# A change to a kernel

A Trainium2 kernel in raw Bass for eight cores. Each change is traced through the code before it is run; then its result is given, and at the end why.

## The inputs

From the reference program:

~~~python
kernel_name = 'mk_seq_preln_d1_jaxref_1024_0ae786'
def setup_inputs(seed: int = 0):
    np.random.seed(seed)
    _w = jnp.asarray
    def _L0_attn_setup():
        import jax, jax.numpy as jnp
        import numpy as np
        DIMS = 1024
        STATE = 2 * DIMS
        EPS = 1e-08
        def _rmsnorm(v, scale):
            d = v.shape[-1]
            n = jnp.sqrt(jnp.sum(v * v, axis=-1, keepdims=True)) * d ** (-0.5)
            return scale * v / (n + EPS)
        key = jax.random.key(seed)
        ks = jax.random.split(key, 5)
        x = jax.random.normal(ks[0], (4, 2048, DIMS), dtype=jnp.float32)
        ls_scale = jnp.ones((DIMS // 2,), dtype=jnp.float32)
        rs_scale = jnp.ones((DIMS // 2,), dtype=jnp.float32)
        split_scale = jnp.full((DIMS,), 0.1, dtype=jnp.float32)
        sk = (1.0 / DIMS) ** 0.5
        Wk = jax.random.uniform(ks[1], (DIMS, STATE), jnp.float32, -sk, sk)
        Wugg = jax.random.uniform(ks[2], (DIMS, 3 * STATE), jnp.float32, -sk, sk)
        so = (1.0 / STATE) ** 0.5
        Wout = jax.random.uniform(ks[3], (STATE, DIMS), jnp.float32, -so, so)
        return {'x': x, 'ls_scale': ls_scale, 'rs_scale': rs_scale, 'split_scale': split_scale, 'Wk': Wk, 'Wugg': Wugg, 'Wout': Wout}
    _L0_attn_in = _L0_attn_setup()
    def _L0_ffn_setup():
        import jax, jax.numpy as jnp
        import numpy as np
        D_MODEL, D_FF, N_EXPERTS, TOP_K = (1024, 4096, 4, 2)
        B, S = (4, 2048)
        key = jax.random.key(seed)
        ks = jax.random.split(key, 7)
        s_r = 1.0 / np.sqrt(D_MODEL)
        s_f = 1.0 / np.sqrt(D_FF)
        return {'x': jax.random.normal(ks[0], (B, S, D_MODEL), dtype=jnp.float32), 'Wr': jax.random.uniform(ks[1], (D_MODEL, N_EXPERTS), jnp.float32, -s_r, s_r), 'br': jnp.zeros((N_EXPERTS,), jnp.float32), 'W1': jax.random.uniform(ks[2], (N_EXPERTS, D_MODEL, D_FF), jnp.float32, -s_r, s_r), 'b1': jax.random.uniform(ks[3], (N_EXPERTS, D_FF), jnp.float32, -s_r, s_r), 'W2': jax.random.uniform(ks[4], (N_EXPERTS, D_FF, D_MODEL), jnp.float32, -s_f, s_f), 'b2': jax.random.uniform(ks[5], (N_EXPERTS, D_MODEL), jnp.float32, -s_f, s_f)}
    _L0_ffn_in = _L0_ffn_setup()
    _d = {
        "L0_attn_x": _L0_attn_in["x"],
        "L0_attn_ls_scale": _L0_attn_in["ls_scale"],
        "L0_attn_rs_scale": _L0_attn_in["rs_scale"],
        "L0_attn_split_scale": _L0_attn_in["split_scale"],
        "L0_attn_Wk": _L0_attn_in["Wk"],
        "L0_attn_Wugg": _L0_attn_in["Wugg"],
        "L0_attn_Wout": _L0_attn_in["Wout"],
        "L0_ffn_Wr": _L0_ffn_in["Wr"],
        "L0_ffn_br": _L0_ffn_in["br"],
        "L0_ffn_W1": _L0_ffn_in["W1"],
        "L0_ffn_b1": _L0_ffn_in["b1"],
        "L0_ffn_W2": _L0_ffn_in["W2"],
        "L0_ffn_b2": _L0_ffn_in["b2"],
    }
    _x0 = _d["L0_attn_x"]
    _d["L0_attn_x"] = jax.random.normal(jax.random.fold_in(jax.random.key(seed), 1), (8, 4096, 1024), dtype=_x0.dtype)
    del _x0
    return _d
~~~

## The kernel

This version passes the check below. Parts that the changes do not touch are left out, as marked.

~~~python
import contextlib
import numpy as np
import concourse.bass as bass
import concourse.mybir as mybir
from concourse.bass_utils import run_bass_kernel_spmd
F32 = mybir.dt.float32
BF16 = mybir.dt.bfloat16
I32 = mybir.dt.int32
AF = mybir.ActivationFunctionType
ALU = mybir.AluOpType
AX = mybir.AxisListType
D = 1024
S = 4096
STN = 2048
DFF = 4096
NE = 4
T = 512
MT = 4
KC = 8
NG = 4
NCH = S // T
NT = S // 128
JF = 32
NFULL = 2 * S // T - NE + 1
NMORE = NE - 1
NB = NFULL + NE + NMORE
CAP = S + T
NSLOT = NE * CAP
PAD = S
# ... lines 30 to 41 stand in the diff
FIRST = 3
JPOS = 12
JEXP = 8
def block_order():
# ... lines 46 to 49 left out
ORDER = block_order()
NQ = NFULL + NMORE
def entry(b):
    kind, k = ORDER[b]
    return k if kind == "full" else NQ + k
def unit_order():
    units = []
    for g in range(NG):
        if g in (0, NG - 1):
            units += [(g, c, jj) for c in range(NCH) for jj in range(4)]
# ... lines 60 to 62 left out
UNITS = unit_order()
NU = len(UNITS)
LAST = {(g, jj): i for i, (g, c, jj) in enumerate(UNITS)}
def tensor_order():
    seq = []
    for i, (g, c, jj) in enumerate(UNITS):
# ... lines 69 to 74 stand in the diff
        seq += out_order(t)
    return seq + [("R", NCH - 1)]
def out_order(t):
# ... lines 78 to 80 left out
def bank_order(seq):
    bank, before, last, n = {}, {}, {}, 0
    for what in seq:
        for w in {"P": range(4), "R": range(1)}.get(what[0], ()):
            key = what + (w,)
            if what[0] == "R":
                b = 5
            else:
                n = (n + 1) % (6 if what[1] < NU - 32 else 5)
                b = n
            bank[key] = b
            before[key] = last.get(b)
            last[b] = key
    return bank, before
SEQ = tensor_order()
BANK, BEFORE = bank_order(SEQ)
class Own:
    def __init__(self, eng, sem):
        self.eng, self.sem, self.n, self.at = eng, sem, {}, None
# ... lines 100 to 108 stand in the diff
def build_program():
    nc = bass.Bass("TRN2", target_bir_lowering=False)
    x_in = nc.dram_tensor("x_in", [S, D], F32, kind="ExternalInput").ap()
    ls_in = nc.dram_tensor("ls_scale", [512], F32, kind="ExternalInput").ap()
    rs_in = nc.dram_tensor("rs_scale", [512], F32, kind="ExternalInput").ap()
    sp_in = nc.dram_tensor("split_scale", [D], F32, kind="ExternalInput").ap()
    wk_in = nc.dram_tensor("Wk", [D, STN], F32, kind="ExternalInput").ap()
    wugg_in = nc.dram_tensor("Wugg", [D, 3 * STN], F32, kind="ExternalInput").ap()
    wout_in = nc.dram_tensor("Wout", [STN, D], F32, kind="ExternalInput").ap()
    wr_in = nc.dram_tensor("Wr", [D, NE], F32, kind="ExternalInput").ap()
    br_in = nc.dram_tensor("br", [NE], F32, kind="ExternalInput").ap()
    w1_in = nc.dram_tensor("W1", [NE, D, DFF], F32, kind="ExternalInput").ap()
    b1_in = nc.dram_tensor("b1", [NE, DFF], F32, kind="ExternalInput").ap()
    w2_in = nc.dram_tensor("W2", [NE, DFF, D], F32, kind="ExternalInput").ap()
    b2_in = nc.dram_tensor("b2", [NE, D], F32, kind="ExternalInput").ap()
# ... lines 124 to 130 stand in the diff
    y_t = y_out.rearrange("(t p) d -> t p d", p=128)
    xn2_t = sxn2.rearrange("(t p) d -> t p d", p=128)
    wk_p = wk_in.rearrange("(k p) c -> p k c", p=128)
    wugg_p = wugg_in.rearrange("(k p) (w jc) -> p k w jc", p=128, w=3)
    wout_p = wout_in.rearrange("(k p) c -> p k c", p=128)
    w1_p = w1_in.rearrange("e (k p) c -> e p k c", p=128)
    w2_p = w2_in.rearrange("e (g j p) (h c) -> e h g p j c", j=8, p=128, c=512)
    with contextlib.ExitStack() as stack:
# ... lines 139 to 142 left out
        sc_sb = E(nc.sbuf_tensor("sc_sb", [128, KC], F32))
        cst = E(nc.sbuf_tensor("cst", [128, 2], F32))
        brb = E(nc.sbuf_tensor("brb", [128, NE], F32))
# ... lines 146 to 155 left out
        g8 = E(nc.sbuf_tensor("g8", [128, MT, 2], F32))
# ... lines 157 to 159 left out
        nm8 = E(nc.sbuf_tensor("nm8", [128, MT, 2], F32))
# ... lines 161 to 163 left out
        brd = E(nc.sbuf_tensor("brd", [128, NE], F32))
# ... lines 165 to 203 left out
        b1s = E(nc.sbuf_tensor("b1s", [128, 128], F32))
# ... lines 205 to 207 left out
        A = phase_a.enter_context
        xnT = A(nc.sbuf_tensor("xnT", [128, NCH, KC, T], BF16))
        wa = A(nc.sbuf_tensor("wa", [128, 4, KC, 4, 128], BF16))
        ktile = A(nc.sbuf_tensor("ktile", [128, 2, T + 1], F32))
        ut = A(nc.sbuf_tensor("ut", [128, 2, T], F32))
        hneg = A(nc.sbuf_tensor("hneg", [128, 2, T], F32))
        gob = A(nc.sbuf_tensor("gob", [128, 2, T], BF16))
        ost = A(nc.sbuf_tensor("ost", [128, 4, T], BF16))
        early = contextlib.ExitStack()
        xl = early.enter_context(nc.sbuf_tensor("xl", [128, 8, D], F32))
        xn1 = early.enter_context(nc.sbuf_tensor("xn1", [128, 8, D], BF16))
        idf = early.enter_context(nc.sbuf_tensor("idf", [128, 128], F32))
        b1v = early.enter_context(nc.sbuf_tensor("b1v", [128, 128], F32))
        iii = early.enter_context(nc.sbuf_tensor("iii", [128, 128], I32))
        tini = early.enter_context(nc.sbuf_tensor("tini", [128, NSLOT // 128, 2], I32))
        lsrs = early.enter_context(nc.sbuf_tensor("lsrs", [128, 2, KC], F32))
        early.close()
        late = contextlib.ExitStack()
        wout = late.enter_context(nc.sbuf_tensor("wout", [128, 16, D], BF16))
        wrd = late.enter_context(nc.sbuf_tensor("wrd", [128, NE - 1, D], F32))
        xr = late.enter_context(nc.sbuf_tensor("xr", [128, MT, D], F32))
        om0 = late.enter_context(nc.sbuf_tensor("om0", [128, 16, T], BF16))
# ... lines 230 to 236 left out
        xT = E(nc.sbuf_tensor("xT", [128, KC, T], BF16))
# ... lines 238 to 241 left out
        h1 = E(nc.sbuf_tensor("h1", [128, JF, T], BF16))
# ... lines 243 to 245 left out
        ring_j = E(nc.sbuf_tensor("ring_j", [128, 4096], BF16))
        ring = ([ring_x[:, i, :] for i in range(4)] + [ring_a[:, i, :] for i in range(4)]
                + [ring_s[:, 0:4096], ring_o[:, 0, :], ring_o[:, 1, :], ring_w[:, 0:4096], ring_j[:]])
# ... lines 249 to 255 stand in the diff
            if i < 8:
                gp.dma_start(out=sW1[e, i], in_=w1_p[e][:, :, i * 512:(i + 1) * 512]).then_inc(sem[f"cv{e}"], 16)
            else:
                h, g = (i - 8) // 4, (i - 8) % 4
                gp.dma_start(out=sW2[e, i - 8], in_=w2_p[e, h, g]).then_inc(sem[f"cv{e}"], 16)
        def sync_program(sp):
# ... lines 262 to 267 stand in the diff
            c = sem["l_c"]
            sp.dma_start(allow_slow_non_contiguous=True, out=lsrs[:, 0, 0:4],
                         in_=ls_in.rearrange("(a p) -> p a", p=128)).then_inc(c, 16)
            sp.dma_start(allow_slow_non_contiguous=True, out=lsrs[:, 0, 4:8],
                         in_=rs_in.rearrange("(a p) -> p a", p=128)).then_inc(c, 16)
# ... lines 273 to 285 stand in the diff
                sp.wait_ge(sem["l_tini"], 16)
                sp.wait_ge(sem["p_b1"], 1)
                sp.dma_start(out=xr[:].rearrange("p m d -> p (m d)"),
                             in_=wr_in.rearrange("d e -> (d e)")[None, :].broadcast_to([128, D * NE])
                             ).then_inc(sem["l_wrb"], 16)
            def store_outs(i):
                g, c, jj = UNITS[i]
# ... lines 293 to 304 stand in the diff
                        if 16 <= t < NT:
# ... lines 306 to 315 stand in the diff
                             in_=b2_in[e][None, :].broadcast_to([128, D])).then_inc(sem["l_b2"], 16)
            def load_piece(b, i, e):
                n = 16 * b + i
                if n >= R:
                    wait_piece_used(sp, n - R)
                elif n < 8:
                    sp.wait_ge(sem["p_a"], 4 * NU)
                elif n == 9:
                    sp.wait_ge(sem["p_o"], 4 * (NCH - 1))
                elif n == 11:
                    sp.wait_ge(sem["v_dot"], NT)
                elif n == 12:
                    sp.wait_ge(sem["a_hi"], NT)
                    for k in range(2):
                        sp.wait_ge(sem[f"st_h{k}"], 16 * NT // 2)
                src = sW1[e, i] if i < 8 else sW2[e, i - 8]
                sp.dma_start(out=ring[n % R], in_=src.rearrange("p k c -> p (k c)")
                             ).then_inc(sem[f"l_r{n % R}"], 16)
            def block_weights(b):
                kind, k = ORDER[b]
                if b >= 2:
                    sp.wait_ge(sem["a_ge"], JF * (b - 1))
                    sp.wait_ge(sem["v_b2"], MT * (b - 1))
                if kind == "end":
                    expert_weights(b, k)
                    return
                with sp.register(f"e{b}") as r:
                    sp.reg_load(r, schi[0:1, k:k + 1])
                    for e in range(NE if b > 0 else NE - 1):
                        with sp.If_eq(r, e):
                            expert_weights(b, e)
            def expert_weights(b, e):
                sp.wait_ge(sem[f"cv{e}"], 16 * 16)
# ... lines 349 to 351 left out
            each_block(sp, block_weights)
        def each_block(eng, body):
            body(0)
            eng.wait_ge(sem["v_sched"], 1)
# ... lines 356 to 377 left out
        def gpsimd_program(gp):
            row_end = gp.to_reg(S - 1)
            first_end = gp.to_reg(T * (FIRST + 1) - 1)
# ... lines 381 to 385 left out
            gp.iota(kt[:], pattern=[[0, NE], [T, 8]], base=T, channel_multiplier=0,
                    allow_small_or_imprecise_dtypes=True).then_inc(sem["g_iota"], 1)
            gp.iota(pcol[:], pattern=[[0, 1]], base=0, channel_multiplier=1,
                    allow_small_or_imprecise_dtypes=True).then_inc(sem["g_iota"], 1)
            gp.iota(p4[:], pattern=[[128, MT]], base=0, channel_multiplier=1,
                    allow_small_or_imprecise_dtypes=True).then_inc(sem["g_iota"], 1)
# ... lines 392 to 405 stand in the diff
                    gp.wait_ge(sem["l_tini"], 16)
                for k in range(2):
                    for m in range(MT):
                        gp.indirect_dma_start(
# ... lines 410 to 437 stand in the diff
                if t >= 4:
                    gp.wait_ge(sem[f"st_y{t % 4}"], 16 * (t // 4))
                    gp.wait_ge(sem["v_dot"], t - 3)
                    gp.wait_ge(sem["a_hi"], t - 3)
                gp.dma_start(out=xr[:, t % 4, :], in_=x_t[t]).then_inc(sem[f"l_xr{t % 4}"], 16)
            def store_y(t):
                gp.wait_ge(sem["v_add"], t + 1)
# ... lines 445 to 448 left out
            def gather_tab(b):
                if b == 0:
                    gp.wait_ge(sem["v_first"], 1)
                    for i in range(2):
                        gp.wait_ge(sem[f"st_t{i}"], 16 * 8 * (FIRST + 1) // 2)
                if b == 1:
                    gp.wait_ge(sem["v_sched"], 1)
                    for i in range(2):
                        gp.wait_ge(sem[f"st_t{i}"], 16 * 8 * NCH // 2)
# ... lines 458 to 462 left out
            def gather_x(b):
                if b == 0:
                    gp.wait_ge(sem["p_a"], 4 * (NU - 32 + 4 * 3))
# ... lines 466 to 473 left out
                rows, end = (sxn2, row_end) if b > 0 else (sxn2[0:T * (FIRST + 1)], first_end)
# ... lines 475 to 500 left out
            def scatter_y(b):
                kind, k = ORDER[b]
# ... lines 503 to 514 left out
            gp.wait_ge(sem["v_dot"], NT)
            gather_y(0)
            scatter_table(NCH - 1)
            gather_tab(1)
            gather_x(1)
            def block_rows(b):
# ... lines 521 to 524 left out
                if b < LATE // 4:
                    for k in range(4):
                        conv(gp, 64 - LATE + 4 * b + k)
# ... lines 528 to 532 left out
        def vector_program(dv):
            own = Own(dv, sem)
            def op(instr, name="v_own"):
                own.inc(instr, name)
                own.wait()
            dv.wait_ge(sem["g_iota"], 8)
            op(dv.tensor_single_scalar(idb[:], iii[:], 0.0, ALU.is_equal), "v_set")
            op(dv.tensor_single_scalar(idf[:], iii[:], 0.0, ALU.is_equal), "v_set")
            op(dv.tensor_single_scalar(tri[:], iii[:], 0.0, ALU.is_lt), "v_set")
            op(dv.memset(ones[:], 1.0), "v_set")
            op(dv.memset(cst[:, 0:1], LN_EPS), "v_set")
            op(dv.memset(ktile[:, :, 0:1], 1.0), "v_set")
            op(dv.memset(hcar[:], 0.0), "v_set")
            op(dv.memset(tini[:, :, 0:1], PAD), "v_set")
            op(dv.memset(tini[:, :, 1:2], 0), "v_set")
            op(dv.memset(cm[:], 0.0))
# ... lines 549 to 557 stand in the diff
                for h in range(2):
                    op(dv.bn_stats(bnb[:, m, h, :], xl[:, t % 8, h * 512:(h + 1) * 512]))
                for h in range(2):
                    op(dv.bn_aggr(mv[:, m, h, :], bnb[:, m, h, :]))
            def ln1_var(c):
# ... lines 563 to 567 left out
                op(dv.tensor_single_scalar(m1[:, q], st4[:, 0, :], 0.5, ALU.mult))
# ... lines 569 to 572 left out
                op(dv.tensor_add(tt[:, 8:12], t8[:, :, 0], t8[:, :, 1]), "v_st")
            def ln1_scale(c):
# ... lines 575 to 578 left out
                if c >= 1:
                    dv.wait_ge(sem["a_x1"], 4 * c)
                for h in range(2):
                    op(dv.tensor_mul(g8[:, :, h], s8[:, :, h], r))
                op(dv.tensor_single_scalar(g8[:], g8[:], RMS_EPS, ALU.add))
                op(dv.reciprocal(g8[:], g8[:]))
                for h in range(2):
                    op(dv.tensor_mul(g8[:, :, h], g8[:, :, h], r))
                for h in range(2):
                    op(dv.scalar_tensor_tensor(nm8[:, :, h], m1[:, q], -1.0, g8[:, :, h], ALU.mult, ALU.mult),
                       "v_g8" if h == 1 else "v_own")
                op(dv.tensor_single_scalar(aa[:, q], r, 1.0, ALU.add))
                op(dv.scalar_tensor_tensor(bb[:, q], m1[:, q], -1.0, r, ALU.mult, ALU.mult))
            def scan(i):
                g, c, jj = UNITS[i]
                b = i % 2
                dv.wait_ge(sem["p_a"], 4 * i + 2)
                dv.wait_ge(sem["a_g"], gate_value(i, 0))
                op(dv.tensor_mul(ut[:, b, :], pb[BANK["P", i, 1]][:, 0:512], ut[:, b, :]), "v_u")
                dv.wait_ge(sem["a_g"], gate_value(i, 2))
                op(dv.scalar_tensor_tensor(ut[:, b, :], ktile[:, b, 1:T + 1], 1.0, ut[:, b, :],
                                           ALU.subtract, ALU.mult))
                h0 = hcar[:, 0:1] if c == 0 else hcar[:, 1 + jj:2 + jj]
# ... lines 602 to 610 stand in the diff
                for e in range(1, NE):
                    op(dv.tensor_sub(wrd[:, e - 1, :], wrraw[:, :, e], wrraw[:, :, 0]),
                       "v_wr" if e == NE - 1 else "v_own")
            def ln2_sums(t):
                m = t % 4
                dv.wait_ge(sem["a_base"], t + 1)
                dv.wait_ge(sem["p_o"], t + 1)
                for h in range(2):
                    op(dv.scalar_tensor_tensor(xr[:, m, h * 512:(h + 1) * 512], pb[6 + h][:, 0:512], 1.0,
                                               xr[:, m, h * 512:(h + 1) * 512], ALU.mult, ALU.add,
                                               accum_out=sm[:, t, h:h + 1]), "v_add" if h == 1 else "v_own")
                op(dv.tensor_scalar(m2n[:, t:t + 1], sm[:, t, 0:1], sm[:, t, 1:2], -1.0 / D, ALU.add, ALU.mult),
                   "v_m2")
            def ln2_dots(t):
                for e in range(1, NE):
                    op(dv.scalar_tensor_tensor(junk[:], xr[:, t % 4, :], m2n[:, t:t + 1], wrd[:, e - 1, :],
                                               ALU.add, ALU.mult, accum_out=lraw[:, t, e:e + 1]),
                       "v_dot" if e == NE - 1 else "v_own")
            def route_masks(c):
                q = slice(4 * c, 4 * c + 4)
                dv.wait_ge(sem["a_r2"], 4 * c + 4)
                op(dv.tensor_mul(lg[:], lraw[:, q, :], r2[:, q].unsqueeze(2).broadcast_to([128, MT, NE])))
                op(dv.tensor_add(lg[:], lg[:], brd[:].unsqueeze(1).broadcast_to([128, MT, NE])))
                op(dv.reduce_max(mx[:], lg[:], axis=AX.X))
                op(dv.tensor_sub(ex[:], lg[:], mx[:].unsqueeze(2).broadcast_to([128, MT, NE])), "v_mx")
                ea = lg[:].unsqueeze(3).broadcast_to([128, MT, NE, NE])
                eb = lg[:].unsqueeze(2).broadcast_to([128, MT, NE, NE])
                op(dv.tensor_tensor(gt[:, 0], ea, eb, ALU.is_ge))
                op(dv.tensor_tensor(gt[:, 1], ea, eb, ALU.is_gt))
                op(dv.tensor_mul(gt[:], gt[:], lu[:].unsqueeze(2).broadcast_to([128, 2, MT, NE, NE])))
# ... lines 641 to 644 left out
                op(dv.tensor_single_scalar(mkb[:], win[:], 1.5, ALU.is_gt), "v_own" if c == NCH - 1 else "v_mk")
# ... lines 646 to 649 left out
                    op(dv.tensor_copy(cmf[:], cm[:]), "v_mk")
# ... lines 651 to 676 left out
                op(dv.tensor_scalar(tix[:, 0, :], p4[:], fe[:, 1:2], None, ALU.add), "v_first")
                op(dv.tensor_scalar(oh[:], bio[:, 1:1 + NE], fe[:, 0:1], None, ALU.is_equal))
            def schedule():
                ge, ee, ks = (sch[:, i, 0:NQ] for i in range(3))
                row = sch[:, 3, :]
                op(dv.tensor_copy(cnt[:], pb[BANK["R", NCH - 1, 0]][:, 16:20]), "v_n")
                op(dv.tensor_tensor(ktg[:], cnt[:].unsqueeze(2).broadcast_to([128, NE, 8]), kt[:], ALU.is_ge))
                op(dv.reduce_sum(kb[:], ktg[:], axis=AX.X))
                op(dv.scalar_tensor_tensor(dcnt[:], kb[:], -float(T), cnt[:], ALU.mult, ALU.add))
                op(dv.scalar_tensor_tensor(row[:, NQ:NB], kb[:], float(T), eoff[:, 0:NE], ALU.mult, ALU.add))
# ... lines 687 to 692 left out
                op(dv.tensor_scalar(ks, bio[:], oh[:, 0:1], -1.0, ALU.add, ALU.mult))
                for k in range(NE - 1):
# ... lines 695 to 699 left out
                    op(dv.scalar_tensor_tensor(ks, ge, kb[:, k:k + 1], ks, ALU.mult, ALU.add))
                op(dv.tensor_copy(schi[:, 1:NQ], ee[:, 1:NQ]))
                op(dv.tensor_single_scalar(ks, ks, -float(T), ALU.mult))
                op(dv.scalar_tensor_tensor(row[:, 0:NQ], ee, float(CAP), ks, ALU.mult, ALU.add))
                for m in range(MT):
                    op(dv.tensor_scalar(tix[:, 1:NB, m], row[:, 1:NB], pcol[:, 0:1], float(m * 128),
                                        ALU.add, ALU.add))
# ... lines 707 to 711 left out
                op(dv.tensor_scalar(rti[:, NE:NE + NMORE], bio[:, NFULL:NQ], cb[:, NE - 1:NE], None, ALU.is_lt),
                   "v_sched")
            for c in range(3):
# ... lines 715 to 722 stand in the diff
                if t >= 4 and t % 4 == 0:
                    route_masks(t // 4 - 1)
                if t >= 4 and t % 4 == 3:
                    route_rows(t // 4 - 1)
            for i, (g, c, jj) in enumerate(UNITS):
                scan(i)
                if g == 0 and c + 3 < NCH:
                    ln1_stats(c + 3, jj)
                if g == 0 and jj == 0 and c + 2 < NCH:
                    ln1_scale(c + 2)
                if g == 0 and jj == 3 and c + 3 < NCH:
# ... lines 734 to 736 left out
                if i >= NU - 32 + LAG:
                    out_rows(i - (NU - 32) - LAG)
            def evict_x(b):
                base = 4 - 4 * (b % 2) if b > 0 else 0
                for f in range(4):
                    dv.wait_ge(sem["p_x"], 4 * b + f + 1)
                    op(dv.tensor_copy(xT[:, 2 * f:2 * f + 2, :],
                                      pbb[base + f][:, 0:1024].rearrange("p (k t) -> p k t", k=2)), "v_xT")
            for t in range(NT - LAG, NT):
                out_rows(t)
                if t == NT - 4:
                    dv.wait_ge(sem["p_a"], 4 * NU)
                    evict_x(0)
            route_masks(NCH - 1)
            route_rows(NCH - 1)
            schedule()
            def block_sums(b):
# ... lines 754 to 759 left out
                last = ORDER[b][0] == "end"
                if last:
# ... lines 762 to 764 left out
                for m in range(MT):
                    if last:
                        op(dv.tensor_scalar(acc[:, m, :], b2b[:, b % 2, :], w[:, m, 1:2], None, ALU.mult), "v_b2")
                    else:
                        op(dv.scalar_tensor_tensor(acc[:, m, :], b2b[:, b % 2, :], w[:, m, 1:2], yg[:, m, :],
                                                   ALU.mult, ALU.add), "v_b2")
                for h in range(2):
                    for m in range(MT):
                        dv.wait_ge(sem["p_2"], 8 * b + 4 * h + m + 1)
                        bank = pb[(base + 4 * (1 - h)) % 8 + m]
                        op(dv.scalar_tensor_tensor(acc[:, m, h * 512:(h + 1) * 512], bank[:, 0:512], w[:, m, 1:2],
                                                   acc[:, m, h * 512:(h + 1) * 512], ALU.mult, ALU.add), "v_ev")
                if last:
                    dv.wait_ge(sem["l_yg"], 64 * (b + 1))
                    for m in range(MT):
                        op(dv.tensor_add(acc[:, m, :], acc[:, m, :], yg[:, m, :]), "v_y")
# ... lines 781 to 788 stand in the diff
                if c >= 1:
                    ac.wait_ge(sem["v_g8"], c)
                op(ac.activation(ln[:, 0:8], tt[:, 0:8], AF.Ln))
                op(ac.activation(ln[:, 8:12], tt[:, 8:12], AF.Ln, scale=0.5, bias=cst[:, 0:1]))
                op(ac.activation(sq[:, 0:8], ln[:, 0:8], AF.Exp, scale=0.5))
                op(ac.activation(sq[:, 8:12], ln[:, 8:12], AF.Exp, scale=-0.5), "a_r1")
# ... lines 795 to 813 stand in the diff
                    ac.wait_ge(sem["v_set"], 9)
                if i >= 2:
                    ac.wait_ge(sem["v_o"], i - 1)
                for w in (0, 2, 3):
                    ac.wait_ge(sem["p_a"], 4 * i + w + 1)
                    dst = {0: ut[:, b, :], 2: ktile[:, b, 1:T + 1], 3: gob[:, b, :]}[w]
                    op(ac.activation(dst, pb[BANK["P", i, w]][:, 0:512], AF.Sigmoid), "a_g")
            def residual(t):
                ac.wait_ge(sem[f"l_xr{t % 4}"], 16 * (t // 4 + 1))
                op(ac.activation(xr[:, t % 4, :], xr[:, t % 4, :], AF.Identity,
                                 bias=bb[:, t:t + 1], scale=aa[:, t:t + 1]), "a_base")
            def norm2(t):
                ac.wait_ge(sem["v_m2"], t + 1)
                op(ac.activation(junk2[:], xr[:, t % 4, :], AF.Square, bias=m2n[:, t:t + 1],
                                 accum_out=ssq[:, t:t + 1]))
                op(ac.activation(lnv2[:, t:t + 1], ssq[:, t:t + 1], AF.Ln, scale=1.0 / D, bias=cst[:, 0:1]))
                op(ac.activation(r2[:, t:t + 1], lnv2[:, t:t + 1], AF.Exp, scale=-0.5), "a_r2")
                op(ac.activation(nb2[:, t:t + 1], m2n[:, t:t + 1], AF.Copy, scale=r2[:, t:t + 1]))
                if t >= 2:
                    ac.wait_ge(sem[f"st_h{t % 2}"], 16 * (t // 2))
                op(ac.activation(hi[:, t % 2, :], xr[:, t % 4, :], AF.Identity,
                                 bias=nb2[:, t:t + 1], scale=r2[:, t:t + 1]), "a_hi")
# ... lines 836 to 843 stand in the diff
                    apply1(c, m)
                if c == 0:
                    for f in range(4):
                        evict_x1(0, f)
            def out_rows(t):
                if t + 1 < NT:
                    residual(t + 1)
                if t >= 1:
                    norm2(t - 1)
                if t >= 4 and t % 4 == 1:
                    exps(t // 4 - 1)
            for i, (g, c, jj) in enumerate(UNITS):
                gates(i)
                if g == 0:
                    if c + 1 < NCH:
                        for f in ((0,), (1,), (2, 3), ())[jj]:
                            evict_x1(c + 1, f)
                    if c + 2 < NCH:
                        if jj == 0:
# ... lines 863 to 868 stand in the diff
                    out_rows(i - (NU - 32) - LAG)
            for t in range(NT - LAG, NT):
                out_rows(t)
            norm2(NT - 1)
            def block_gelus(b):
                base = 4 * (b % 2)
                ac.wait_ge(sem["l_b1"], 16 * (b + 1))
                if b == 0:
                    ac.wait_ge(sem["p_o"], NT)
                for j in range(JF):
                    if b == 0 and j == JEXP:
                        exps(NCH - 1)
                    ac.wait_ge(sem["p_1"], JF * b + j + 1)
                    ac.activation(h1[:, j, :], pb[base + j % 4][:, 0:512], AF.Gelu,
                                  bias=b1c[:, b % 2, j:j + 1]).then_inc(sem["a_ge"], 1)
            each_block(ac, block_gelus)
        def tensor_program(pe):
# ... lines 886 to 891 stand in the diff
                    kc = 2 * f + k
                    for m in range(MT):
                        i = pe.transpose(pbb[6 + f % 2][:, k * 512 + m * 128:k * 512 + (m + 1) * 128],
                                         xn1[:, (4 * c + m) % 8, kc * 128:(kc + 1) * 128], idb[:])
                i.then_inc(sem["p_t1"], 1)
            def wait_bank(*use):
# ... lines 898 to 900 left out
                if was[0] == "R":
                    pe.wait_ge(sem["v_tab"], was[1] + 1)
                elif was[2] == 1:
                    pe.wait_ge(sem["v_u"], was[1] + 1)
                else:
                    pe.wait_ge(sem["a_g"], gate_value(was[1], was[2]))
            def projections(i):
# ... lines 908 to 932 stand in the diff
                bank = pb[BANK["R", c, 0]]
                wait_bank("R", c, 0)
                pe.wait_ge(sem["v_mk"], c + 1)
                pe.matmul(bank[:, 0:16], lhsT=tri[:], rhs=mkb[:].rearrange("p m e -> p (m e)"), start=True, stop=False)
                for m in range(MT - 1):
                    pe.matmul(bank[:, NE * (m + 1):16], lhsT=ones[:],
                              rhs=mkb[:, m:m + 1, :].broadcast_to([128, MT - 1 - m, NE]), start=False, stop=False)
                i = pe.matmul(bank[:, 0:16], lhsT=ones[:], rhs=cmb[:].unsqueeze(1).broadcast_to([128, MT, NE]),
# ... lines 941 to 943 left out
                if c == NCH - 1:
                    i = pe.matmul(bank[:, 16:20], lhsT=ones[:], rhs=cmf[:], start=True, stop=True)
                i.then_inc(sem["p_pos"], 1)
            def transposes2(b):
                base = 4 - 4 * (b % 2) if b > 0 else 0
                if b == 0:
                    pe.wait_ge(sem["a_g"], 3 * NU)
                    pe.wait_ge(sem["v_u"], NU)
                pe.wait_ge(sem["l_xg"], 64 * (b + 1))
                for f in range(4):
                    for k in range(2):
                        for m in range(MT):
                            kc = 2 * f + k
# ... lines 957 to 968 stand in the diff
                elif what[0] == "T":
                    transposes1(what[1], what[2])
                elif what[0] == "O":
# ... lines 972 to 977 stand in the diff
                pe.wait_ge(sem[f"l_r{n % R}"], 16 * (n // R + 1))
            def expert_block(b, r):
                base = 4 * (b % 2)
                oth = 4 - base
                for j in range(JF):
                    n = 16 * b + j // 4
                    if b == 0 and j == JPOS:
                        positions(NCH - 1)
# ... lines 986 to 989 left out
                    for kc in range(KC):
                        col = kc * 512 + (j % 4) * 128
                        i = pe.matmul(pb[base + j % 4][:, 0:r * 128], lhsT=ring[n % R][:, col:col + 128],
                                      rhs=xT[:, kc, 0:r * 128], start=(kc == 0), stop=(kc == KC - 1))
                    i.then_inc(sem["p_1"], 1)
                if b == 0:
                    pe.wait_ge(sem["v_add"], NT)
                    pe.wait_ge(sem["v_tab"], NCH)
                    pe.wait_ge(sem["v_sched"], 1)
                if b >= 1:
                    pe.wait_ge(sem["v_ev"], 8 * b)
                for h in range(2):
                    to = oth if h == 0 else base
# ... lines 1003 to 1028 left out
            def block_tiles(b):
                kind, k = ORDER[b]
# ... lines 1031 to 1067 left out
def kernel(L0_attn_x, L0_attn_ls_scale, L0_attn_rs_scale, L0_attn_split_scale,
# ... lines 1069 to 1071 left out
    B = x.shape[0]
    weights = {
# ... lines 1074 to 1079 left out
    weights = {k: np.ascontiguousarray(np.asarray(v, dtype=np.float32))
# ... lines 1081 to 1090 left out
~~~

## The check

Each version is built for the chip and then run in the instruction-level simulator with its race detector on. The run must end, and the outputs must be finite and agree with the reference within bounds. A version can fail by a data race, a semaphore race, a deadlock, NaN or inf, wrong values, a read of memory that it has not written, or a refusal by the build. The simulator fills memory that was never written with NaN and refuses most reads of bytes that still belong to an earlier tile.

## Change 1, to the kernel above

~~~diff
--- before.py
+++ after.py
@@ -30,12 +30,12 @@
 R = 13
 LN_EPS = 1e-5
 RMS_EPS = 1e-8
-SEMS = ("l_c l_x0 l_x1 l_x2 l_x3 l_x4 l_x5 l_x6 l_x7 l_wa0 l_wa1 l_wa2 l_wa3 l_wo l_wrb l_tini st_o0 st_o1 st_o2 st_o3 l_om0 l_om1 "
+SEMS = ("l_c l_b1v l_x0 l_x1 l_x2 l_x3 l_x4 l_x5 l_x6 l_x7 l_wa0 l_wa1 l_wa2 l_wa3 l_wx l_wo l_wrb l_tini st_o0 st_o1 st_o2 st_o3 l_om0 l_om1 "
         "l_xr0 l_xr1 l_xr2 l_xr3 st_y0 st_y1 st_y2 st_y3 st_h0 st_h1 cv0 cv1 cv2 cv3 st_t0 st_t1 "
         "l_id0 l_id1 l_b1 l_b2 l_xg l_yg st_sc "
         "g_iota p_a p_t1 p_o p_pos p_b1 p_x p_1 p_2 p_2p "
         "a_own a_g a_f a_r1 a_x1 a_base a_r2 a_hi a_ex a_b1 a_ge "
-        "v_own v_set v_st v_g8 v_u v_o v_wr v_add v_m2 v_dot v_mx v_mk v_first v_tab v_n v_sched "
+        "v_own v_set v_x1 v_f v_st v_g8 v_u v_o v_wr v_add v_m2 v_dot v_mx v_mk v_first v_tab v_n v_sched "
         "v_xT v_b2 v_ev v_y").split() + [f"l_r{i}" for i in range(R)]
 LAG = 5
 LATE = 16
@@ -69,6 +69,8 @@
         seq.append(("P", i))
         if g == 0 and c + 1 < NCH:
             seq += [("T", c + 1, f) for f in ((0,), (1,), (2, 3), ())[jj]]
+        if i == 30:
+            seq.append(("B", 0))
         if g == NG - 1:
             seq += out_order(i - (NU - 32) - LAG)
     for t in range(32 - LAG, NT):
@@ -100,9 +102,9 @@
     def wait(self):
         if self.at is not None:
             self.eng.wait_ge(self.sem[self.at], self.n[self.at])
-    def inc(self, instr, name):
-        instr.then_inc(self.sem[name], 1)
-        self.n[name] = self.n.get(name, 0) + 1
+    def inc(self, instr, name, by=1):
+        instr.then_inc(self.sem[name], by)
+        self.n[name] = self.n.get(name, 0) + by
         self.at = name
 def gate_value(i, w):
     return 3 * i + {0: 1, 2: 2, 3: 3}[w]
@@ -124,7 +126,7 @@
     y_out = nc.dram_tensor("y_out", [S, D], F32, kind="ExternalOutput").ap()
     sW1 = nc.dram_tensor("sW1", [NE, 8, 128, KC, 512], BF16, kind="Internal").ap()
     sW2 = nc.dram_tensor("sW2", [NE, 8, 128, 8, 512], BF16, kind="Internal").ap()
-    souts = nc.dram_tensor("souts", [NCH, 128, 16, T], BF16, kind="Internal").ap()
+    souts = nc.dram_tensor("souts", [NCH, 128, 12, T], BF16, kind="Internal").ap()
     sxn2 = nc.dram_tensor("sxn2", [S, D], BF16, kind="Internal").ap()
     stab = nc.dram_tensor("stab", [NSLOT, 2], I32, kind="Internal").ap()
     x_t = x_in.rearrange("(t p) d -> t p d", p=128)
@@ -249,7 +251,16 @@
         pb = [E(nc.psum_tensor(f"pb{i}", [128, 512], F32)) for i in range(8)]
         pbb = [pb[i][:].bitcast(BF16) for i in range(8)]
         sem = {n: E(nc.semaphore(n)) for n in SEMS}
-        om = [om0[:], xnT[:, 0:2].rearrange("p c k t -> p (c k) t")]
+        om1 = xnT[:, 0:2].rearrange("p c k t -> p (c k) t")
+        wax = om0[:].rearrange("p k t -> p (k t)").rearrange("p (s k w c) -> p s k w c", s=2, w=4, c=128)
+        def om(c, k):
+            return om0[:, k, :] if c % 2 == 0 else om1[:, (k + 4) % 16, :]
+        def weights(g, c, jj):
+            if g == 1 and jj < 2:
+                return wax[:, jj]
+            if (g, c, jj) == (NG - 1, 0, 3):
+                return wax[:, 0]
+            return wa[:, jj]
         wrraw = xr[:].rearrange("p m d -> p (m d)").rearrange("p (d e) -> p d e", e=NE)
         def conv(gp, k):
             e, i = k // 16, k % 16
@@ -262,6 +273,8 @@
             def load_x(t):
                 if t >= 8:
                     sp.wait_ge(sem["a_x1"], t - 7)
+                    if t < 12:
+                        sp.wait_ge(sem["v_x1"], t - 7)
                 sp.dma_start(out=xl[:, t % 8, :], in_=x_t[t]).then_inc(sem[f"l_x{t % 8}"], 16)
             for t in range(4):
                 load_x(t)
@@ -273,13 +286,13 @@
             sp.dma_start(allow_slow_non_contiguous=True, out=lsrs[:, 1, :],
                          in_=sp_in.rearrange("(a p) -> p a", p=128)).then_inc(c, 16)
             sp.dma_start(out=brb[:], in_=br_in[None, :].broadcast_to([128, NE])).then_inc(c, 16)
-            sp.dma_start(out=b1v[:], in_=b1_in.rearrange("e (x y) -> (e x) y", y=128)).then_inc(c, 16)
             for t in range(4, 8):
                 load_x(t)
             sp.wait_ge(sem["v_set"], 9)
             sp.dma_start(out=stab.rearrange("(p x) w -> p x w", p=128), in_=tini[:]).then_inc(sem["l_tini"], 16)
             for t in range(8, 16):
                 load_x(t)
+            sp.dma_start(out=b1v[:], in_=b1_in.rearrange("e (x y) -> (e x) y", y=128)).then_inc(sem["l_b1v"], 16)
             def load_wr():
                 sp.wait_ge(sem["a_x1"], NT)
                 sp.wait_ge(sem["p_t1"], 4 * NCH)
@@ -293,12 +306,17 @@
                 sp.wait_ge(sem["v_o"], i + 1)
                 sp.dma_start(out=souts[c][:, 4 * g + jj, :], in_=ost[:, i % 4, :]).then_inc(sem[f"st_o{i % 4}"], 16)
             def load_om(c):
-                if c >= 2:
+                if c == 0:
+                    sp.wait_ge(sem["p_a"], 4 * (NU - 28))
+                elif c == 1:
+                    sp.wait_ge(sem["p_a"], 4 * (NU - 24))
+                else:
                     sp.wait_ge(sem["p_o"], 4 * (c - 1))
-                last = NU - 32 + 4 * c + 3
                 for k in range(4):
-                    sp.wait_ge(sem[f"st_o{k}"], 16 * ((last - k) // 4 + 1))
-                sp.dma_start(out=om[c % 2], in_=souts[c]).then_inc(sem[f"l_om{c % 2}"], 16)
+                    sp.wait_ge(sem[f"st_o{k}"], 16 * (NU - 32) // 4)
+                for k in (0, 4, 8):
+                    sp.dma_start(out=om0[:, k:k + 4, :] if c % 2 == 0 else om1[:, k + 4:k + 8, :],
+                                 in_=souts[c][:, k:k + 4, :]).then_inc(sem[f"l_om{c % 2}"], 16)
             for i, (g, c, jj) in enumerate(UNITS):
                 if g == 0:
                     for t in ((4 * c + 14, 4 * c + 15), (), (4 * c + 16,), (4 * c + 17,))[jj]:
@@ -306,10 +324,13 @@
                             load_x(t)
                 if (g, c, jj) == (1, 0, 0):
                     load_wr()
-                store_outs(i)
-                if g == NG - 1 and jj == 3:
-                    load_om(c)
+                if g < NG - 1:
+                    store_outs(i)
+            for c in range(NCH):
+                load_om(c)
             sp.wait_ge(sem["v_first"], 1)
+            sp.wait_ge(sem["a_b1"], 1)
+            sp.wait_ge(sem["v_o"], NU)
             def load_biases(b, e):
                 sp.dma_start(out=b1c[:, b % 2, :], in_=b1s[:, e * JF:(e + 1) * JF]).then_inc(sem["l_b1"], 16)
                 sp.dma_start(out=b2b[:, b % 2, :],
@@ -392,14 +413,15 @@
             gp.iota(eoff[:], pattern=[[0, MT], [CAP, NE]], base=0, channel_multiplier=0,
                     allow_small_or_imprecise_dtypes=True).then_inc(sem["g_iota"], 1)
             gp.iota(iuv[:], pattern=[[-1, NE], [1, NE]], base=0, channel_multiplier=0).then_inc(sem["g_iota"], 1)
-            def load_wa(g, jj):
+            def load_wa(g, jj, to, s):
                 j = 4 * g + jj
                 col = slice(j * 128, (j + 1) * 128)
-                s = sem[f"l_wa{jj}"]
-                gp.dma_start(out=wa[:, jj, :, 0, :], in_=wugg_p[:, :, 1, col]).then_inc(s, 16)
-                gp.dma_start(out=wa[:, jj, :, 1, :], in_=wugg_p[:, :, 0, col]).then_inc(s, 16)
-                gp.dma_start(out=wa[:, jj, :, 2, :], in_=wk_p[:, :, col]).then_inc(s, 16)
-                gp.dma_start(out=wa[:, jj, :, 3, :], in_=wugg_p[:, :, 2, col]).then_inc(s, 16)
+                gp.dma_start(out=to[:, :, 0, :], in_=wugg_p[:, :, 1, col]).then_inc(s, 16)
+                gp.dma_start(out=to[:, :, 1, :], in_=wugg_p[:, :, 0, col]).then_inc(s, 16)
+                gp.dma_start(out=to[:, :, 2, :], in_=wk_p[:, :, col]).then_inc(s, 16)
+                gp.dma_start(out=to[:, :, 3, :], in_=wugg_p[:, :, 2, col]).then_inc(s, 16)
+            def load_group(g, jj):
+                load_wa(g, jj, weights(g, 1, jj), sem[f"l_wa{jj}"])
             def scatter_table(c):
                 gp.wait_ge(sem["v_tab"], c + 1)
                 if c == 0:
@@ -410,28 +432,34 @@
                             out=stab, out_offset=bass.IndirectOffsetOnAxis(ap=sidx[:, c % 2, k, m:m + 1], axis=0),
                             in_=tabr[:, c % 2, k, m, :], in_offset=None,
                             bounds_check=slot_end, oob_is_err=False).then_inc(sem[f"st_t{c % 2}"], 16)
-            load_wa(0, 0)
+            load_group(0, 0)
             gp.wait_ge(sem["l_x3"], 16)
             for jj in range(1, 4):
-                load_wa(0, jj)
+                load_group(0, jj)
             n_conv = 0
             for i, (g, c, jj) in enumerate(UNITS):
-                if i == 32:
+                if i in (12, 18):
+                    gp.wait_ge(sem["p_a"], 4 * (i + 1))
+                    load_group(1, (i - 12) // 6)
+                if i in (44, 48):
+                    gp.wait_ge(sem["p_a"], 4 * (i + 1))
+                    load_group(2, (i - 44) // 4)
+                if g + 1 < NG and i == LAST[g, jj] and not (g < 2 and jj < 2):
+                    gp.wait_ge(sem["p_a"], 4 * (i + 1))
+                    load_group(g + 1, jj)
+                if i == 72:
+                    gp.wait_ge(sem["p_a"], 4 * (i + 1))
+                    load_wa(NG - 1, 3, weights(NG - 1, 0, 3), sem["l_wx"])
+                if i in (52, 60, 68, 76):
+                    k = (i - 52) // 8
+                    gp.wait_ge(sem["p_a"], 4 * (i + 1))
                     gp.wait_ge(sem["a_x1"], NT)
-                    gp.wait_ge(sem["p_t1"], 4 * NCH)
-                    for k in range(4):
-                        gp.dma_start(out=wout[:, 4 * k:4 * k + 4, :],
-                                     in_=wout_p[:, 4 * k:4 * k + 4, :]).then_inc(sem["l_wo"], 16)
-                if g + 1 < NG and i == LAST[g, jj]:
-                    gp.wait_ge(sem["p_a"], 4 * (i + 1))
-                    load_wa(g + 1, jj)
-                if i >= 2 and (i % 32 < 24 or i % 4 == 3) and i % 4 != 2 and n_conv < 64 - LATE:
+                    gp.dma_start(out=wout[:, 4 * k:4 * k + 4, :],
+                                 in_=wout_p[:, 4 * k:4 * k + 4, :]).then_inc(sem["l_wo"], 16)
+                if i >= 2 and i % 2 == 0 and n_conv < 64 - LATE:
                     gp.wait_ge(sem["p_a"], 4 * (i + 1))
                     conv(gp, n_conv)
                     n_conv += 1
-            while n_conv < 64 - LATE:
-                conv(gp, n_conv)
-                n_conv += 1
             def load_xr(t):
                 if t == 0:
                     gp.wait_ge(sem["v_wr"], 1)
@@ -549,9 +577,17 @@
             op(dv.memset(lraw[:, :, 0:1], 0.0))
             op(dv.tensor_single_scalar(lu[:, 0], iuv[:], 0.0, ALU.is_gt))
             op(dv.tensor_single_scalar(lu[:, 1], iuv[:], 0.0, ALU.is_lt))
-            dv.wait_ge(sem["l_c"], 80)
-            op(dv.tensor_sub(brd[:], brb[:], brb[:, 0:1].broadcast_to([128, NE])))
-            op(dv.tensor_mul(sc_sb[:], lsrs[:, 0, :], lsrs[:, 1, :]), "v_set")
+            def set_scales():
+                dv.wait_ge(sem["l_c"], 64)
+                op(dv.tensor_sub(brd[:], brb[:], brb[:, 0:1].broadcast_to([128, NE])))
+                op(dv.tensor_mul(sc_sb[:], lsrs[:, 0, :], lsrs[:, 1, :]), "v_set")
+            def apply1_right(m):
+                op(dv.tensor_scalar(xn1[:, m, 512:1024], xl[:, m, 512:1024], g8[:, m, 1:2], nm8[:, m, 1:2],
+                                    ALU.mult, ALU.add), "v_x1")
+            def evict_x1_odd(f):
+                dv.wait_ge(sem["p_t1"], f + 1)
+                op(dv.tensor_scalar(xnT[:, 0, 2 * f + 1, :], pbb[6 + f % 2][:, 512:1024],
+                                    sc_sb[:, 2 * f + 1:2 * f + 2], None, ALU.mult), "v_f")
             def ln1_stats(c, m):
                 t = 4 * c + m
                 dv.wait_ge(sem[f"l_x{t % 8}"], 16 * (t // 8 + 1))
@@ -602,9 +638,17 @@
                 op(dv.tensor_tensor_scan(hneg[:, b, :], ktile[:, b, 0:T], ut[:, b, :], h0, ALU.mult, ALU.add))
                 op(dv.tensor_mul(hcar[:, 1 + jj:2 + jj], hneg[:, b, T - 1:T], ktile[:, b, T:T + 1]))
                 dv.wait_ge(sem["a_g"], gate_value(i, 3))
-                if i >= 4:
+                to = ost[:, i % 4, :]
+                if g == NG - 1:
+                    to = om(c, 12 + jj)
+                    if jj == 0:
+                        if c >= 2:
+                            dv.wait_ge(sem["p_o"], 4 * (c - 1))
+                        else:
+                            dv.wait_ge(sem["p_a"], 4 * (NU - 32 + 4 * c))
+                elif i >= 4:
                     dv.wait_ge(sem[f"st_o{i % 4}"], 16 * (i // 4))
-                op(dv.scalar_tensor_tensor(ost[:, i % 4, :], hneg[:, b, :], -1.0, gob[:, b, :], ALU.mult, ALU.mult),
+                op(dv.scalar_tensor_tensor(to, hneg[:, b, :], -1.0, gob[:, b, :], ALU.mult, ALU.mult),
                    "v_o")
             def router_weights():
                 dv.wait_ge(sem["l_wrb"], 16)
@@ -715,8 +759,15 @@
                 for m in range(MT):
                     ln1_stats(c, m)
                 ln1_var(c)
+                if c == 0:
+                    set_scales()
                 if c < 2:
                     ln1_scale(c)
+                if c == 0:
+                    for m in range(MT):
+                        apply1_right(m)
+                    for f in range(4):
+                        evict_x1_odd(f)
             def out_rows(t):
                 ln2_sums(t)
                 ln2_dots(t)
@@ -781,8 +832,8 @@
             each_block(dv, block_sums)
         def scalar_program(ac):
             own = Own(ac, sem)
-            def op(instr, name="a_own"):
-                own.inc(instr, name)
+            def op(instr, name="a_own", by=1):
+                own.inc(instr, name, by)
                 own.wait()
             def ln1_roots(c):
                 ac.wait_ge(sem["v_st"], c + 1)
@@ -795,19 +846,19 @@
             def evict_x1(c, f):
                 ac.wait_ge(sem["p_t1"], 4 * c + f + 1)
                 ac.wait_ge(sem["v_set"], 10)
-                for k in range(2):
+                for k in range(2 if c > 0 else 1):
                     kc = 2 * f + k
                     op(ac.activation(xnT[:, c, kc, :], pbb[6 + f % 2][:, k * 512:(k + 1) * 512],
-                                     AF.Copy, scale=sc_sb[:, kc:kc + 1]), "a_f")
+                                     AF.Copy, scale=sc_sb[:, kc:kc + 1]), "a_f", 1 if c > 0 else 2)
             def apply1(c, m):
                 ac.wait_ge(sem["v_g8"], c + 1)
                 if c >= 2:
                     ac.wait_ge(sem["p_t1"], 4 * (c - 1))
                 t = 4 * c + m
-                for h in range(2):
+                for h in range(2 if c > 0 else 1):
                     op(ac.activation(xn1[:, t % 8, h * 512:(h + 1) * 512], xl[:, t % 8, h * 512:(h + 1) * 512],
                                      AF.Identity, bias=nm8[:, m, h:h + 1], scale=g8[:, m, h:h + 1]),
-                       "a_x1" if h == 1 else "a_own")
+                       "a_x1" if h == 1 or c == 0 else "a_own")
             def gates(i):
                 b = i % 2
                 if i == 0:
@@ -836,8 +887,6 @@
             def exps(c):
                 ac.wait_ge(sem["v_mx"], c + 1)
                 op(ac.activation(ex[:], ex[:], AF.Exp), "a_ex")
-            ac.wait_ge(sem["p_b1"], 1)
-            op(ac.copy(b1s[:], pb[0][:, 0:128]), "a_b1")
             for c in range(2):
                 ln1_roots(c)
                 for m in range(MT):
@@ -863,6 +912,9 @@
                             ln1_roots(c + 2)
                         for m in ((), (0,), (1,), (2, 3))[jj]:
                             apply1(c + 2, m)
+                if i == 31:
+                    ac.wait_ge(sem["p_b1"], 1)
+                    op(ac.copy(b1s[:], pb[6][:, 0:128]), "a_b1")
                 if i == NU - 32 + LAG - 1:
                     residual(0)
                 if i >= NU - 32 + LAG:
@@ -886,6 +938,10 @@
             def transposes1(c, f):
                 n = 4 * c + f
                 pe.wait_ge(sem["a_x1"], 4 * (c + 1))
+                if c == 0 and f >= 2:
+                    pe.wait_ge(sem["v_x1"], 4)
+                if 2 <= n <= 5:
+                    pe.wait_ge(sem["v_f"], n - 1)
                 if n >= 2:
                     pe.wait_ge(sem["a_f"], 2 * (n - 1))
                 for k in range(2):
@@ -908,25 +964,30 @@
                 g, c, jj = UNITS[i]
                 if g == 0 and jj == 0:
                     pe.wait_ge(sem["a_f"], 8 * (c + 1))
-                if c == 0:
+                    pe.wait_ge(sem["v_f"], 4)
+                if (g, c, jj) == (NG - 1, 0, 3):
+                    pe.wait_ge(sem["l_wx"], 64)
+                elif c == 0 or (g, c, jj) == (NG - 1, 1, 3):
                     pe.wait_ge(sem[f"l_wa{jj}"], 64 * (g + 1))
                 for w in range(4):
                     wait_bank("P", i, w)
                     for kc in range(KC):
-                        mm = pe.matmul(pb[BANK["P", i, w]][:, 0:512], lhsT=wa[:, jj, kc, w, :], rhs=xnT[:, c, kc, :],
+                        mm = pe.matmul(pb[BANK["P", i, w]][:, 0:512], lhsT=weights(g, c, jj)[:, kc, w, :], rhs=xnT[:, c, kc, :],
                                        start=(kc == 0), stop=(kc == KC - 1))
                     mm.then_inc(sem["p_a"], 1)
             def out_projection(t):
                 c, m = t // MT, t % MT
                 if m == 0:
-                    pe.wait_ge(sem[f"l_om{c % 2}"], 16 * (c // 2 + 1))
+                    pe.wait_ge(sem[f"l_om{c % 2}"], 48 * (c // 2 + 1))
+                    pe.wait_ge(sem["v_o"], NU - 32 + 4 * (c + 1))
                 if t == 0:
+                    pe.wait_ge(sem["a_b1"], 1)
                     pe.wait_ge(sem["l_wo"], 64)
                 if t >= 1:
                     pe.wait_ge(sem["v_add"], t)
                 for k in range(16):
                     for h in range(2):
-                        i = pe.matmul(pb[6 + h][:, 0:512], lhsT=om[c % 2][:, k, m * 128:(m + 1) * 128],
+                        i = pe.matmul(pb[6 + h][:, 0:512], lhsT=om(c, k)[:, m * 128:(m + 1) * 128],
                                       rhs=wout[:, k, h * 512:(h + 1) * 512], start=(k == 0), stop=(k == 15))
                 i.then_inc(sem["p_o"], 1)
             def positions(c):
@@ -957,12 +1018,9 @@
                             i = pe.transpose(pbb[base + f][:, k * 512 + m * 128:k * 512 + (m + 1) * 128],
                                              xg[:, m, kc * 128:(kc + 1) * 128], idb[:])
                     i.then_inc(sem["p_x"], 1)
-            pe.wait_ge(sem["l_c"], 80)
             pe.wait_ge(sem["v_set"], 9)
-            pe.transpose(pb[0][:, 0:128], b1v[:], idf[:]).then_inc(sem["p_b1"], 1)
             for f in range(4):
                 transposes1(0, f)
-            pe.wait_ge(sem["a_b1"], 1)
             for what in SEQ:
                 if what[0] == "P":
                     projections(what[1])
@@ -972,6 +1030,10 @@
                     out_projection(what[1])
                     if what[1] == NT - 4:
                         transposes2(0)
+                elif what[0] == "B":
+                    pe.wait_ge(sem["l_b1v"], 16)
+                    pe.wait_ge(sem["a_f"], 8 * NCH)
+                    pe.transpose(pb[6][:, 0:128], b1v[:], idf[:]).then_inc(sem["p_b1"], 1)
                 elif what[1] < NCH - 1:
                     positions(what[1])
             def landed(n):
~~~

### Trace

**1. Hunks.**
- SEMS: adds `l_b1v`, `l_wx`, `v_x1`, `v_f`.
- `tensor_order`: `("B", 0)` after unit 30.
- `Own.inc`: step `by`.
- `souts`: 12 planes.
- `om1`, `wax` (a view of `om0`), `om(c, k)`, `weights`.
- `load_x`: `v_x1` wait for t 8..11.
- `b1v` load: onto `l_b1v`, after `load_x(15)`.
- `load_om`: new waits, three DMAs.
- Sync loop: no stores for g=3; waits on `a_b1`, `v_o`.
- `load_wa`/`load_group`; GpSimd schedule for weights, `wout`, `conv`.
- Vector: `set_scales`, `apply1_right`, `evict_x1_odd`.
- `scan`: g=3 writes into `om`.
- Vector prologue calls these.
- Scalar: `by`; half work for c=0; `b1s` copy from `pb[6]` at i=31.
- Tensor: waits in `transposes1`, `projections`, `out_projection`; b1 transpose moved.

**2. Counts.** NU=128. `l_c` keeps four DMAs, 64, matching `set_scales`. `v_set` still reaches 10. `a_f` gives 8 per chunk (4×2 for c=0). `conv` runs at even i from 2 to 96: 48 = 64−LATE, so the dropped `while` has nothing left. `st_o{k}`: 96 stores, 24 each, 384 = 16·96//4. `l_om`: three DMAs, 48 per chunk. `l_wa{jj}` gains 64 per group; `l_wo` reaches 64.

**3. `xn1` halves for c=0.** ScalarE now writes columns 0:512, and `apply1_right` writes 512:1024. `transposes1(0, f)` reads kc=2f, 2f+1. So f=0,1 read columns 0:512 after `a_x1 >= 4`, and f=2,3 add `v_x1 >= 4`. `load_x(8..11)` waits for both readers. ScalarE's next `g8` dependence is on `v_g8`, and `ln1_scale(1)` follows `apply1_right` through `own.wait()`. This is ordered.

**4. Two readers of one PSUM bank.** `pbb[i]` is `pb[i]` as bf16, 1024 elements = 2 KiB, one bank. For c=0 and each f:
- VectorE `evict_x1_odd(f)`: `dv.wait_ge(sem["p_t1"], f + 1)`, then reads `pbb[6 + f % 2][:, 512:1024]`.
- ScalarE `evict_x1(0, f)`: waits `p_t1 >= f + 1` and `v_set >= 10`, then reads `pbb[6 + f % 2][:, 0:512]` (k=0 only).

Does any wait order one against the other? `v_set` 10 comes from `set_scales`, which precedes `evict_x1_odd`. `v_f` is awaited only in `transposes1` and `projections`, and `a_f` only on TensorE in the printed lines.

f=0: both read bank 6, all 128 partitions, released by `p_t1`=1.

f=1: bank 7, `p_t1`=2, with no cross wait.

f=2: TensorE waits `v_f >= 1` and `a_f >= 2` before it overwrites bank 6, then `p_t1`=3 frees both readers together. f=3 repeats this on bank 7.

The Trainium skill, "PSUM — Partial Sum Buffer", states that two different engines on one bank × quadrant at once raise `PSUM_COLLISION`. This includes a ScalarE read with a VectorE read, and disjoint columns. Before the change ScalarE read both halves alone. Now the pair is unordered four times: a bank conflict.

**5. TensorE overwrite of banks 6/7.** n=2,3 wait `v_f` 1,2. n=4 (bank 6, last f=2) waits `v_f` 3 and `a_f` 6. n=5 waits 4 and 8. The writer side is covered, which does not order the readers.

**6. `wax` against early buffers.** `late` opens after `early.close()`, so it may reuse those bytes. Per partition, early holds `xl` 32768, `xn1` 16384, `idf` 512, `b1v` 512, `iii` 512, `tini` 144·2·4=1152 and `lsrs` 64, 51904 in all. Late holds `wout` 32768, `wrd` 12288 and `xr` 16384, so `om0` would start at 61440 under in-order placement. On that arithmetic the load at i=12 touches no live early tensor; the placement code is not printed. `wout` would cover `xl`, and its loads wait `a_x1 >= NT`.

**7. Weight slots.** Lines 60 to 62 (unit order for g=1,2) are left out.
- `weights(1, 1, jj)` is `wax[:, jj]`, loaded at i=12 and 18 on `l_wa0`/`l_wa1` to 128. These are issued after `p_a` shows that 64 was consumed.
- `load_group(2, 0/1)` at i=44, 48 writes `wa[:, 0/1]`, last read in g=0 (i=28, 29).
- i=72 rewrites `wax[:, 0]` after `p_a >= 292`; g=1 ended at unit 63.
- Unit (3,0,3) waits `l_wx` 64; unit (3,1,3) waits `l_wa3` 256.

No overlap appears.

**8. `om0`/`om1`.** `wax[:, 0]` is `om0` planes 0..7 and `wax[:, 1]` is planes 8..15.
- `scan` (g=3, c=0) writes planes 12..15 after `p_a >= 384`. These are disjoint from planes 0..7, which unit 99 reads.
- `load_om(0)` writes 0..11 after `p_a >= 400`, the end of unit 99.
- For c=1, `om(1, 12+jj)` is `om1` planes 0..3, part of `xnT` chunk 0, last read at unit 99; the wait is 4·100=400.
- `load_om(1)` writes planes 4..15, which include chunk 1, last read at unit 103; the wait is 416.
- For c≥2, `p_o >= 4(c−1)` ends chunk c−2's reads. The read `(k+4)%16` matches the load offset.

Can the new waits deadlock? For c=2, `scan(104)` needs `p_o >= 4`. O(3) needs `v_add >= 3`, from `out_rows(2)` at i=103, earlier on VectorE. O(0) needs `v_o >= 100`. For c=7, `scan(124)` needs `p_o` 24, which needs `v_add` 23 from i=123. `out_order` is left out; the printed lines show no cycle.

**9. b1 transpose.** It waits `l_b1v` and `a_f >= 64`. The last `evict_x1(7, f)` is at i=26, so bank 6 is free. `idf` is covered by `v_set` 9. The copy at i=31 waits `p_b1`, O(0) waits `a_b1`, and the sync engine waits `a_b1` before the bias loads. Dropping `a_b1` ahead of the projections is safe because `pb[0]` is no longer used here. The dropped `l_c` wait guarded only `b1v` on TensorE.

**10. Legality.** `evict_x1_odd` has one PSUM tensor input, an aligned bf16 read, an SBUF output and an fp32 pointer scalar. `apply1_right` has two fp32 pointer scalars of the same dtype. The compute increment of 2 departs from the advice in the Trainium skill, "Trainium Kernel Development and Optimization", that compute semaphores step by 1. Every printed `a_f` wait is an even value or the engine's own count, so no wait lands between steps. Whether the build refuses it, the printed lines do not show.

**11. Weighing.** Counts, reloads and aliasing close on printed waits. The unordered ScalarE and VectorE reads of banks 6 and 7 in step 4 exist on every schedule and arise at `p_t1`=1, before any other new access of risk. The increment of 2 is only a possible refusal. The forecast is a PSUM bank conflict in the c=0 eviction.

Verdict before the run: it fails with a data race (chance of passing: 22 in 100).

### Result

The version failed with a data race.

~~~text
PsumBankConflict: PSUM bank conflict (core 0): Activation READ(pb6) and the earlier DVE READ(pb6) both use PSUM bank 6, partitions 0-31, and nothing orders them: the earlier instruction is DVE instruction #53 and engine Activation is only synchronized with DVE instructions through #46.
Prior Instruction I-4145 : DVE TensorScalarPtr out=[dt.bfloat16@xnT_set+512:[[32768, 128], [1, 512]]] in=[dt.bfloat16@pb6_set+512:[[1024, 128], [1, 512]], dt.float32@sc_sb_set+1:[[8, 128], [1, 1]]] op0=AluOpType.mult reverse0=False op1=AluOpType.bypass reverse1=False apply_transpose=False is_tensor_scalar_addr=False is_scalar_tensor_tensor=False is_tensor_tensor_scan=False negate_second_output=False  update:S[v_f]++1
Current Instruction I-8549 : ACT Activation out=[dt.bfloat16@xnT_set:[[32768, 128], [1, 512]]] in=[dt.bfloat16@pb6_set:[[1024, 128], [1, 512]], 0, dt.float32@sc_sb_set:[[8, 128], [1, 1]], 0] func=ActivationFunctionType.Copy  update:S[a_f]+=2
~~~

## Trying a fix

Step 4 found this fault. The DVE read of `pb6` at `+512`, instruction #53, is `evict_x1_odd(0)`; the Activation read is `evict_x1(0, 0)`, synchronized only through #46. A wait on `v_f` in `evict_x1` orders each pair, banks 6 and 7 alike.

~~~diff
--- before.py
+++ after.py
@@ -847,4 +847,6 @@
                 ac.wait_ge(sem["p_t1"], 4 * c + f + 1)
                 ac.wait_ge(sem["v_set"], 10)
+                if c == 0:
+                    ac.wait_ge(sem["v_f"], f + 1)
                 for k in range(2 if c > 0 else 1):
                     kc = 2 * f + k
~~~

For c=0, ScalarE reads each bank only after VectorE's read has raised `v_f` to `f + 1`. TensorE already waits for both readers before it rewrites the bank. VectorE needs only `p_t1` here, and that needs only earlier evictions, so no cycle forms. The total of `v_f` stays 4. The remaining risk is a hidden fault in the left-out unit order or in the aliasing of `om0`; the traced counts make that the smaller part. Chance of passing: 85 in 100.

The patched version passed the check.

The run confirms that the `v_f` wait orders the reads and that no further fault shows in the simulator; the patched version was not run on a chip. It cures the fault, at the cost of the overlap within each bank; ScalarE on bank 6 may still run beside VectorE on bank 7. A wait on `a_f` in `evict_x1_odd` would serve too. "needs only earlier evictions" is false: `transposes1` also waits on `a_x1` and `v_x1`.

## Why change 1 failed

The rule comes from the Trainium skill, "PSUM — Partial Sum Buffer": two engines on one bank × quadrant at once collide, read against read and on disjoint columns included. Before the change ScalarE read both halves alone, in its own order. On a chip, if the reads overlap in time, this raises `PSUM_COLLISION` and the readers mostly get wrong data (not run).

The trace in hindsight. Step 4 decided it. Two statements are too wide. Step 4 has `v_f` awaited only in `transposes1` and `projections` and `a_f` only on TensorE, but `own.wait()` also makes VectorE wait on its own `v_f` count and ScalarE on its own `a_f` count, which orders neither engine against the other. Step 7 has "`weights(1, 1, jj)` is `wax[:, jj]`", true only for jj 0 and 1; jj 2 and 3 return `wa[:, jj]`. The doubt in step 10 is settled: the build accepted the increment of 2, and the patched version keeps it. Step 6 assumed in-order placement, and steps 7 and 8 rested on the left-out unit order and `out_order`; those lines stand unchanged in the patched version, which passed, and that settles them for the simulator only.

To carry over. When a PSUM eviction is shared between ScalarE and VectorE, list the bank and quadrant that each engine reads per trip: two column halves of one bank released by the same semaphore value can collide unless a wait, direct or through another engine, orders one read after the other.
